# A change to a kernel

A Trainium2 kernel in raw Bass. Each change is traced through the code before it is run; then its result is given, and at the end why.

## The inputs

The reference program's inputs, by name, type and shape:

~~~text
x: float32 [8, 256, 512]
ctx_2048: float32 [8, 256, 512]
L0_xattn_ssm_kernel: float32 [32, 512]
L0_xattn_D: float32 [32]
L0_ffn_gate_up_packed: int32 [2816, 64]
L0_ffn_gate_up_scales: float16 [4, 2816]
L0_ffn_down_packed: int32 [512, 176]
L0_ffn_down_scales: float16 [11, 512]
~~~

## The kernel

This version passes the check below. Parts that the changes do not touch are left out, as marked.

~~~python
from contextlib import ExitStack
import concourse.bass as bass
from concourse import mybir
F32 = mybir.dt.float32
F16 = mybir.dt.float16
I32 = mybir.dt.int32
ALU = mybir.AluOpType
ACT = mybir.ActivationFunctionType
AX = mybir.AxisListType
RMAX = bass.bass_isa.ReduceOp.max
P = 128
EXPONENT = 0x7F800000
TINY = 1e-30
TAP_BITS = 13
CTX_BITS = 6
XLN_BITS = 11
W_BITS = 11
CODE_BITS = 14
H_BITS = 10
LN_EPS = 1e-5
RMS_EPS = 1e-6
def over(ap, *dims):
    return bass.AP(ap.tensor, ap.offset, [ap.ap[0], *dims])
class Chain:
    def __init__(self, eng, sem):
        self.eng, self.sem, self.base, self.n = eng, sem, 0, 0
    def __call__(self, ins):
        self.n += 1
        ins.then_inc(self.sem, 1)
        self.eng.wait_ge(self.sem, self.base + self.n)
    def enter(self, turn, per_turn):
        self.start, self.per = self.n, per_turn
        self.base, self.n = turn * per_turn + self.start, 0
    def leave(self, turns):
        assert self.n == self.per, (self.n, self.per)
        self.base, self.n = 0, self.start + turns * self.per
def xattn_ffn(nc, x, ctx, ssm_kernel, D, gate_up_packed, gate_up_scales, down_packed, down_scales, out):
    B, HD, L = x.shape
    H = ssm_kernel.shape[0]
    CH = HD // H
    GROUPS = 4
    HG = H // GROUPS
    TOK = HG * CH * B
    NT = TOK // P
    LB = L // P
    HC = CH * B
    ROWS = 12
    HW = ROWS * B
    NP_ = 4 * HC + HC // 2
    I = gate_up_packed.shape[0] // 2
    IT = I // P
    OT = 2 * IT
    PAD = P + L
    WG = gate_up_packed.shape[1]
    WD = down_packed.shape[1]
    assert TOK == 512 and CH == 8 and B == 8 and LB == 4 and NT == 4
    x_t = x.rearrange("b (t r) l -> t r b l", r=P // B)
    ctx_t = ctx.rearrange("b (t r) l -> t r b l", r=P // B)
    out_t = out.rearrange("b (t r) l -> t r b l", r=P // B)
    with ExitStack() as stack:
        def sb(name, shape, dt):
            return stack.enter_context(nc.sbuf_tensor(name, shape, dt))
        def sem(name):
            return stack.enter_context(nc.semaphore(name))
        xt = sb("xt", [P, 2, NT, L], F32)
        ct = sb("ct", [P, NT, L], F32)
# ... lines 67 to 87 left out
        sc = sb("sc", [P, 4 * OT + 4 * IT], F32)
# ... lines 89 to 98 left out
        CHUNK = 2 * L
# ... lines 100 to 106 left out
        LATE = 6 * P
# ... lines 108 to 114 left out
        psA = stack.enter_context(nc.psum_tensor("psA", [P, 4, 512], F32))
        psF = stack.enter_context(nc.psum_tensor("psF", [P, 4, 512], F32))
        toe_dram = nc.dram_tensor("toe_scratch", [H, 2 * PAD], F16, kind="Internal").ap()
        pow_dram = nc.dram_tensor("pow_scratch", [H], F32, kind="Internal").ap()
# ... lines 119 to 123 left out
        ctx_in = sem("ctx_in")
# ... lines 125 to 135 left out
        codes_ready = sem("codes_ready")
        whole_ready = sem("whole_ready")
        whi_ready = sem("whi_ready")
        wlo_ready = sem("wlo_ready")
# ... lines 140 to 158 left out
        xl_turned = sem("xl_turned")
# ... lines 160 to 171 left out
        DOWN_BLOCKS = ((0, 6), (6, IT))
        chunks = [(False, t, range(t, min(t + 2, OT))) for t in range(0, OT, 2)] \
            + [(True, t, range(*b)) for t in range(4) for b in DOWN_BLOCKS]
        NCH = len(chunks)
        BEFORE = 3
        EARLY = BEFORE + HG + 2
        AFTER = dict(zip(range(EARLY, NCH), (0, 2, 3, 4, 5, 6)))
        assert len(AFTER) == NCH - EARLY == 6
        def banks_of(c):
            return 2 * ((c if c < EARLY else AFTER[c] + 1) % 2)
        def staged(c):
            if c >= EARLY:
                return late_codes, late_whole, late_hi, late_lo, late_signs
            return codes[c % 2], whole[c % 2], w_hi[c % 2], w_lo[c % 2], signs
        def split_views(c, whole_c, parts):
            down, t0, part = chunks[c]
            n = len(part) * (P if down else L)
            if not down:
                return [v[:, 0:n] for v in (whole_c, *parts)]
            return [whole_c[:, 0:n].rearrange("p (w j e) -> p w j e", j=4, e=2)] \
                + [v[:, 0:n].rearrange("p (w e j) -> p w j e", j=4, e=2) for v in parts]
        block = stack.enter_context(nc.Block())
        @block.sync
        def _(sp):
            sp.dma_start(taps, ssm_kernel).then_inc(taps_in, 16)
            sp.dma_start(cst[0:H, 0:1], D.rearrange("(h a) -> h a", a=1)).then_inc(taps_in, 16)
            def load(dst, src, g, s):
                for t in range(NT):
                    sp.dma_start(dst[:, t, :], src[bass.ds(g * NT + t, 1)].rearrange("o r b l -> (o r) b l"))\
                        .then_inc(s, 16)
            sp.dma_start(gs_rows, gate_up_scales.rearrange("g (t o) -> (g t) o", o=P)).then_inc(scales_in, 16)
            sp.dma_start(ds_rows, down_scales.rearrange("g (t o) -> (g t) o", o=P)).then_inc(scales_in, 16)
            load(ct, ctx_t, 0, ctx_in)
            load(xt[:, 0], x_t, 0, x_in)
            sp.wait_ge(taps_ready, 1)
            sp.dma_start(toe_dram, pads.rearrange("p s n -> p (s n)")).then_inc(scratch_stored, 16)
            sp.dma_start(pow_dram.rearrange("(h a) -> h a", a=1), cst[0:H, 3:4]).then_inc(scratch_stored, 16)
            sp.dma_start(packed_gu, gate_up_packed.rearrange("(t o) w -> o t w", o=P)).then_inc(gu_in, 16)
            sp.wait_ge(scratch_stored, 32)
            sp.dma_start(kcol[:, :], bass.AP(pow_dram.tensor, 0, [[0, P], [1, H]])).then_inc(pow_in, 16)
            def load_toeplitz(n, par):
                row = toe_dram[bass.ds(n, 1)]
                sp.dma_start(toe[:, par], bass.AP(row.tensor, row.offset + 1, [[1, P], [PAD, 2], [1, L]]))\
                    .then_inc(toe_in[par], 16)
            for s in range(HG):
                if s >= 2:
                    sp.wait_ge(conv_done, s - 1)
                load_toeplitz(s, s % 2)
                if s == 0:
                    sp.dma_start(packed_d[:, :, :], down_packed.rearrange("(t o) w -> o t w", o=P)).then_inc(down_in, 16)
            def turn(g, first):
                sp.wait_ge(xl_turned, 4 * g + 4)
                load(ct, ctx_t, g + 1, ctx_in)
                for t in range(NT):
                    if not first:
                        sp.wait_ge(stored[t], 16 * g)
                    sp.dma_start(xt[:, bass.ds((g + 1) % 2, 1), t, :].rearrange("p a l -> p (a l)"),
                                 x_t[bass.ds((g + 1) * NT + t, 1)].rearrange("o r b l -> (o r) b l")).then_inc(x_in, 16)
                for s in range(HG):
                    sp.wait_ge(conv_done, 8 * g + 7 + s)
                    load_toeplitz(8 * g + 8 + s, s % 2)
            turn(0, True)
            with sp.Fori(1, GROUPS - 1) as g:
                turn(g, False)
        @block.gpsimd
        def _(pool):
            nc.gpsimd.memset(aT[0:H, 1:4, :], 0.0).then_inc(zeroed, 1)
            nc.gpsimd.memset(ident[:, :], 0.0).then_inc(pool_link, 1)
            nc.gpsimd.memset(identh[:, :], 0.0).then_inc(pool_link, 1)
            pool.wait_ge(pool_link, 2)
            for m in (ident, identh):
                nc.gpsimd.affine_select(out=m[:, :], in_=m[:, :], compare_op=ALU.not_equal, fill=1.0, base=0,
                                        pattern=[[-1, P]], channel_multiplier=1).then_inc(ident_made, 1)
            nc.gpsimd.memset(z[:, :, :, :], 0.0).then_inc(zeroed, 1)
            pool.wait_ge(scale_max, 1)
            nc.gpsimd.partition_all_reduce(cst[:, 6:8], cst[:, 4:6], P, RMAX).then_inc(scale_all, 1)
            def head(n, s):
                if not isinstance(n, int) or n:
                    pool.wait_ge(kv_lo, n)
                k = kT[:, 0, s, 0:HC]
                nc.gpsimd.tensor_tensor(
                    over(prod[:, 0:1], [NP_, LB], [HC, 4], [1, HC]), over(k, [HG * HW, LB], [0, 4], [1, HC]),
                    over(k, [HG * HW, LB], [B, 4], [1, HC]), ALU.mult)
                nc.gpsimd.tensor_tensor(
                    over(prod[:, 4 * HC:4 * HC + 1], [NP_, LB], [1, HC // 2]), over(k, [HG * HW, LB], [1, HC // 2]),
                    over(kT[:, 0, s, HC // 2:HC], [HG * HW, LB], [1, HC // 2]), ALU.mult).then_inc(prod_done, 1)
            def shape(c, v):
                down, t0, part = chunks[c]
                n = len(part) * (P if down else L)
                return v[:, 0:n].rearrange("p (g k) -> p g k", k=P) if down else \
                    v[:, 0:n].rearrange("p (t g k) -> p t g k", g=4, k=P)
            def scale_weights(c):
                down, t0, part = chunks[c]
                pool.wait_ge(codes_ready, c + 1)
                if down:
                    at = 4 * OT + 4 * part[0] + t0
                    by = over(sc[:, at:at + 1], [4, len(part)], [0, P])
                else:
                    by = over(sc[:, t0:t0 + 1], [1, len(part)], [OT, 4], [0, P])
                if c >= 2:
                    pool.wait_ge(wlo_ready, c - 1 if c < EARLY else c)
                nc.gpsimd.tensor_tensor(shape(c, staged(c)[1]), shape(c, staged(c)[0]), by, ALU.mult)\
                    .then_inc(whole_ready, 1)
            def low_weights(c):
                w, hi, lo = split_views(c, staged(c)[1], staged(c)[2:4])
                pool.wait_ge(whi_ready, c + 1)
                if c >= 2:
                    pool.wait_ge(w_turned, 2 * c - (2 if c < EARLY else 0))
                nc.gpsimd.tensor_tensor(lo, w, hi, ALU.subtract).then_inc(wlo_ready, 1)
            def low_products(n, par):
                pool.wait_ge(kv_hi, n + 1)
                nc.gpsimd.tensor_tensor(kv[:, par, 1, :], prod[:, :], kv[:, par, 0, :], ALU.subtract).then_inc(kv_lo, 1)
            pool.wait_ge(ctx_placed, 4)
            head(0, 0)
            pool.wait_ge(scales_ready, 1)
            scale_weights(0)
            scale_weights(1)
            low_weights(0)
            head(1, 1)
            scale_weights(2)
            low_weights(1)
            for s in range(HG):
                c = BEFORE + s
                scale_weights(c)
                if s + 2 < HG:
                    head(s + 2, s + 2)
                low_weights(c - 1)
            for c in range(BEFORE + HG, EARLY):
                scale_weights(c)
                low_weights(c - 1)
            low_weights(EARLY - 1)
            scale_weights(EARLY)
            low_weights(EARLY)
            pool.wait_ge(ctx_placed, 8)
            head(HG, 0)
            scale_weights(EARLY + 1)
            low_products(HG, 0)
            low_weights(EARLY + 1)
            for s in range(HG):
                c = EARLY + 2 + s
# ... lines 312 to 317 left out
                if c < NCH:
                    low_weights(c)
            with pool.Fori(1, GROUPS - 1) as g:
                pool.wait_ge(ctx_placed, 4 * g + 8)
                for s in range(HG):
                    head(8 * g + 8 + s, s)
        @block.vector
        def _(dve):
            link = Chain(dve, dve_link)
            V = nc.vector
            def col(i):
                return small[:, i, :]
            def rsqrt(v, r, a, hv):
                link(V.tensor_scalar(a.bitcast(I32), v.bitcast(I32), 1, None, ALU.logical_shift_right))
                link(V.tensor_scalar(r.bitcast(I32), a.bitcast(I32), -1.0, float(0x5F3759DF), ALU.mult, ALU.add))
                link(V.tensor_scalar(hv, v, -0.5, None, ALU.mult))
                for _ in range(3):
                    link(V.tensor_tensor(a, r, r, ALU.mult))
                    link(V.tensor_tensor(a, a, hv, ALU.mult))
                    link(V.scalar_tensor_tensor(r, a, 1.5, r, ALU.add, ALU.mult))
            def power(dst, src):
                link(V.tensor_scalar(dst, src, TINY, None, ALU.max))
                link(V.tensor_scalar(dst.bitcast(I32), dst.bitcast(I32), EXPONENT, None, ALU.bitwise_and))
            dve.wait_ge(taps_in, 32)
            dve.wait_ge(zeroed, 1)
            tp = [cst[0:H, i:i + 1] for i in range(4)]
            link(V.tensor_tensor(taps[:, 0:1], taps[:, 0:1], tp[0], ALU.add))
            link(V.tensor_reduce(tp[1], taps, AX.X, ALU.max, apply_absolute_value=True))
            power(tp[1], tp[1])
            link(V.reciprocal(tp[2], tp[1]))
# ... lines 348 to 351 left out
            V.tensor_tensor(pads[:, 1, P:PAD], taps, pads[:, 0, P:PAD], ALU.subtract).then_inc(taps_ready, 1)
            def ctx_powers(G):
                dve.wait_ge(ctx_in, 64 * G + 64)
                link(V.tensor_reduce(col(0), ct[:, :, :], AX.X, ALU.max, apply_absolute_value=True))
                power(col(1), col(0))
                link(V.reciprocal(col(2), col(1)))
                link(V.tensor_scalar(col(2), col(2), 2.0 ** CTX_BITS, None, ALU.mult))
            def scale_ctx(G, first):
                for t in range(NT):
                    if t == NT - 1 and not first:
                        dve.wait_ge(result_ready, 4 * G - 4)
                    src = ct[:, t, :].rearrange("p (n l) -> p n l", l=P)
                    dst = cn[:, t, :].rearrange("p (n l) -> p n l", l=P)[:, :, ::-1]
                    last = V.tensor_scalar(dst, src, col(2)[:, t:t + 1], None, ALU.mult)
                last.then_inc(ctx_scaled, 1)
            def moments():
                even, odd = stats[:, :, 1], stats[:, :, 4]
                V.tensor_tensor(col(12), even, odd, ALU.add)
                V.tensor_tensor(col(13), even, odd, ALU.subtract)
                link(V.tensor_tensor(col(4), stats[:, :, 2], stats[:, :, 5], ALU.add))
                V.tensor_scalar(col(12), col(12), 0.5, None, ALU.mult)
                V.tensor_tensor(col(13), col(13), col(13), ALU.mult)
                link(V.tensor_scalar(col(4), col(4), 1.0 / L, LN_EPS, ALU.mult, ALU.add))
                link(V.scalar_tensor_tensor(col(4), col(13), 0.25, col(4), ALU.mult, ALU.add))
                rsqrt(col(4), col(5), col(6), col(7))
            def prep_x(G, slot_x):
                dve.wait_ge(x_in, 64 * G + 64)
                for t in range(NT):
                    last = V.bn_stats(stats[:, t, :], slot_x(t))
                link(last)
                moments()
                link(V.tensor_tensor(col(5), col(5), col(1), ALU.mult))
                for t in range(NT):
                    last = V.tensor_scalar(qn[:, t, :], slot_x(t), col(12)[:, t:t + 1], col(5)[:, t:t + 1],
                                           ALU.subtract, ALU.mult)
                last.then_inc(q_scaled, 1)
            def back_powers(G):
                kg = kc[:, G:G + 1, :] if isinstance(G, int) else kc[:, bass.ds(G, 1), :]
                link(V.scalar_tensor_tensor(col(3), col(1), 2.0 ** -CTX_BITS, kg.rearrange("p a t -> p (a t)"),
                                            ALU.mult, ALU.mult))
            def split_low(n, par):
                dve.wait_ge(kv_hi, n + 1)
                V.tensor_tensor(kv[:, par, 1, :], prod[:, :], kv[:, par, 0, :], ALU.subtract).then_inc(kv_lo, 1)
            def terms(n, s, G):
                dve.wait_ge(conv_done, n + 1)
                if s == 0:
                    dve.wait_ge(q_placed, 4 * G + 4)
                yv, q = psA[:, 0, 0:1], qT[:, 0, s, 0:1]
                qd = qT[:, 0, s, B:B + 1]
                QS, ZS = HG * HW, 8 * HW
                V.tensor_tensor(over(z[:, 0, 0, 0:1], [ZS, LB], [HW, 3], [1, HC]),
                                over(psA[:, 0, HC:HC + 1], [512, LB], [HC, 3], [1, HC]),
                                over(qd, [QS, LB], [B, 3], [1, HC]), ALU.mult)
                V.tensor_tensor(over(z[:, 0, 3, 0:1], [ZS, LB], [HW + B, 4], [1, HC]),
                                over(yv, [512, LB], [HC, 4], [1, HC]),
                                over(q, [QS, LB], [0, 4], [1, HC]), ALU.mult)
                V.tensor_tensor(over(z[:, 0, 7, HC // 2:HC], [ZS, LB], [HC // 2, 2], [1, HC // 2]),
                                over(psA[:, 0, 4 * HC:4 * HC + 1], [512, LB], [0, 2], [1, HC // 2]),
                                over(q, [QS, LB], [HC // 2, 2], [1, HC // 2]), ALU.mult).then_inc(conv_used, 1)
            def sum_terms(n, s):
                dve.wait_ge(conv_used, n + 1)
                z8, tail = z[:, :, :, 0:HC], z[:, :, :, HC:HW]
                link(V.tensor_tensor(z8[:, :, 0:4], z8[:, :, 0:4], z8[:, :, 4:8], ALU.add))
                link(V.tensor_tensor(ze[:, :, :, :], tail[:, :, 4:6], tail[:, :, 6:8], ALU.add))
                link(V.tensor_tensor(z8[:, :, 0:2], z8[:, :, 0:2], z8[:, :, 2:4], ALU.add))
                link(V.tensor_tensor(ze[:, :, 0, :], ze[:, :, 0, :], ze[:, :, 1, :], ALU.add))
                a = aT[:, :, s * HC:(s + 1) * HC]
                link(V.tensor_tensor(a, z8[:, :, 0], z8[:, :, 1], ALU.add))
                V.tensor_tensor(a[:, :, 0:HC // 2], a[:, :, 0:HC // 2], ze[:, :, 0, :], ALU.add)\
                    .then_inc(head_summed, 1)
            def post(G, slot_x):
                for t in range(NT):
                    dve.wait_ge(back_turned, 4 * G + t + 1)
                    if t:
                        dve.wait_ge(x2_ready, 4 * G + t)
                    V.scalar_tensor_tensor(slot_x(t), psA[:, t, :], col(3)[:, t:t + 1], slot_x(t),
                                           ALU.mult, ALU.add).then_inc(x2_ready, 1)
                    if t:
                        V.bn_stats(stats[:, t - 1, :], slot_x(t - 1))
                dve.wait_ge(x2_ready, 4 * G + 4)
                V.memset(col(14), 0.0)
                link(V.bn_stats(stats[:, NT - 1, :], slot_x(NT - 1)))
                moments()
                link(V.tensor_scalar(col(5), col(5), 2.0 ** XLN_BITS, None, ALU.mult))
                for t in range(NT):
                    V.tensor_scalar(xf[:, t, :].rearrange("p (w j e) -> p w j e", j=4, e=2),
                                    slot_x(t).rearrange("p (w e j) -> p w j e", j=4, e=2),
                                    col(12)[:, t:t + 1], col(5)[:, t:t + 1],
                                    ALU.subtract, ALU.mult).then_inc(xf_ready, 1)
                for t in range(NT):
                    dve.wait_ge(xh_ready, 4 * G + t + 1)
                    V.tensor_tensor(xl[:, t, :], xf[:, t, :], xh[:, t, :], ALU.subtract).then_inc(xl_ready, 1)
            def scales_max():
                dve.wait_ge(scales_turned, 2)
                link(V.tensor_copy(sc[:, :], psF[:, 0, :].bitcast(F16)[:, 0:4 * OT + 4 * IT]))
                V.tensor_reduce(cst[:, 4:5], sc[:, 0:4 * OT], AX.X, ALU.max, apply_absolute_value=True)
                V.tensor_reduce(cst[:, 5:6], sc[:, 4 * OT:], AX.X, ALU.max,
                                apply_absolute_value=True).then_inc(scale_max, 1)
            def scales():
                dve.wait_ge(scale_all, 1)
# ... lines 452 to 464 left out
            def unpack(c):
                down, t0, part = chunks[c]
                if c >= EARLY:
                    dve.wait_ge(w_turned, 2 * c)
                elif c >= 2:
                    dve.wait_ge(whole_ready, c - 1)
                if down:
                    words = len(part) * P // 8
                    src = packed_d[:, t0, part[0] * P // 8:part[0] * P // 8 + words]
                else:
                    words = len(part) * WG
                    src = packed_gu[:, t0:t0 + len(part), :].rearrange("p t w -> p (t w)")
                c32 = staged(c)[0][:, 0:8 * words].bitcast(I32).rearrange("p (w j) -> p j w", j=4)
                sign = staged(c)[4][:, 0:4 * words].rearrange("p (j w) -> p j w", j=4)
                if c:
                    dve.wait_ge(codes_ready, c)
                for j in range(4):
                    shift = 9 - 4 * j
                    op = ALU.logical_shift_left if shift > 0 else ALU.logical_shift_right
                    V.tensor_scalar(c32[:, j, :], src, abs(shift), 0x0E000E00, op, ALU.bitwise_and)
                    last = V.tensor_scalar(sign[:, j, :], src, 12 - 4 * j, -0x7FFF8000,
                                           ALU.logical_shift_left, ALU.bitwise_and)
                link(last)
                V.tensor_tensor(c32, c32, sign, ALU.bitwise_or).then_inc(codes_ready, 1)
            def gated(N, p):
                par = p % 2
                dve.wait_ge(up_done, N + 1)
                dve.wait_ge(silu_done, N + 1)
                V.scalar_tensor_tensor(sg[:, par, :], psF[:, 2 * par + 1, :], cst[:, 13:14], sg[:, par, :],
                                       ALU.mult, ALU.mult).then_inc(h_ready, 1)
            def gated_low(N, p):
                dve.wait_ge(h_hi, N + 1)
                V.tensor_tensor(hT[:, p, 1, :], sg[:, p % 2, :], hT[:, p, 0, :], ALU.subtract).then_inc(h_lo, 1)
            def finish(g, t, slot_x):
                dve.wait_ge(y_squared, 4 * g + t + 1)
                v, r, a, hv = (col(i)[:, t:t + 1] for i in (8, 9, 10, 11))
                link(V.tensor_scalar(v, ss[:, t:t + 1], 1.0 / L, cst[:, 15:16], ALU.mult, ALU.add))
                rsqrt(v, r, a, hv)
                V.scalar_tensor_tensor(slot_x(t), y[:, t, :], r, slot_x(t), ALU.mult, ALU.add)\
                    .then_inc(result_ready, 1)
            def first_slot(t):
                return xt[:, 0, t, :]
# ... lines 507 to 516 left out
            for e in range(2):
                rows = slice(64 * e, 64 * e + 64)
                last = V.tensor_copy(kc[rows, :, :].rearrange("p a t -> p (a t)"), kcol[rows, e::2])
            link(last)
            back_powers(0)
            unpack(2)
            dve.wait_ge(zeroed, 2)
            for s in range(HG):
                terms(s, s, 0)
                if s + 1 < HG:
                    split_low(s + 1, (s + 1) % 2)
                unpack(BEFORE + s)
                sum_terms(s, s)
            dve.wait_ge(down_in, 16)
            for c in range(BEFORE + HG, EARLY):
                unpack(c)
            post(0, first_slot)
            unpack(EARLY)
            def turn(g, first):
                def slot(k):
                    return lambda t: xt[:, bass.ds(k % 2, 1), t, :].rearrange("p a l -> p (a l)")
                this_slot, next_slot = slot(g), slot(g + 1)
                N, n = IT * g, HG * (g + 1)
                ctx_powers(g + 1)
                if not first:
                    finish(g - 1, NT - 1, next_slot)
                scale_ctx(g + 1, first)
                gated(N, 0)
                gated_low(N, 0)
                prep_x(g + 1, next_slot)
                back_powers(g + 1)
                gated(N + 1, 1)
                gated_low(N + 1, 1)
                if first:
                    unpack(EARLY + 1)
                else:
                    split_low(n, 0)
                gated(N + 2, 2)
                for s in range(HG):
                    if first and EARLY + 2 + s < NCH:
                        unpack(EARLY + 2 + s)
                    if first:
                        gated_low(N + s + 2, s + 2)
                    terms(n + s, s, g + 1)
                    if not first:
                        if s + 1 < HG:
                            split_low(n + s + 1, (s + 1) % 2)
                        gated_low(N + s + 2, s + 2)
                    sum_terms(n + s, s)
                    gated(N + s + 3, s + 3)
                gated_low(N + IT - 1, IT - 1)
                post(g + 1, next_slot)
                for t in range(NT - 1):
                    finish(g, t, this_slot)
            turn(0, True)
            with dve.Fori(1, GROUPS - 1) as g:
                link.enter(g - 1, LINKS)
                turn(g, False)
                link.leave(GROUPS - 2)
            last = GROUPS - 1
            finish(last - 1, NT - 1, lambda t: xt[:, (last - 1) % 2, t, :])
            for p in range(IT):
                gated(IT * last + p, p)
                gated_low(IT * last + p, p)
            for t in range(NT):
                finish(last, t, lambda t: xt[:, last % 2, t, :])
        @block.scalar
        def _(act):
            S = nc.scalar
            def copy(dst, src):
                return S.activation(dst, src, ACT.Copy)
            def turn_in(dst, turned, placed, G):
                for b in range(LB):
                    act.wait_ge(turned, 4 * G + b + 1)
                    src = psA[:, b, :].rearrange("p (h c) -> p h c", h=HG)
                    copy(dst[:, b, :, 0:HC], src)
                    copy(dst[:, b, :, HC:HW], src[:, :, 0:HC // 2]).then_inc(placed, 1)
            def split_high(n, par):
                act.wait_ge(prod_done, n + 1)
                if not isinstance(n, int) or n >= 2:
                    act.wait_ge(conv_done, n - 1)
                copy(kv[:, par, 0, :], prod[:, :]).then_inc(kv_hi, 1)
            def silu(N, p):
                par = p % 2
                act.wait_ge(gate_done, N + 1)
                if p >= 2:
                    act.wait_ge(h_lo, N - 1)
                S.activation(sg[:, par, :], psF[:, 2 * par, :], ACT.Silu, scale=cst[:, 12:13]).then_inc(silu_done, 1)
            def high(N, p):
                act.wait_ge(h_ready, N + 1)
                copy(hT[:, p, 0, :], sg[:, p % 2, :]).then_inc(h_hi, 1)
            def rows_high(G):
                for t in range(NT):
                    act.wait_ge(xf_ready, 4 * G + t + 1)
                    copy(xh[:, t, :], xf[:, t, :]).then_inc(xh_ready, 1)
            def rows_in(G):
                for b in range(LB):
                    act.wait_ge(xl_turned, 4 * G + b + 1)
                    copy(xlT[:, :, b, :], psA[:, b, :].bitcast(F16).rearrange("p (s t) -> p s t", s=2))\
                        .then_inc(xl_placed, 1)
            UNIT_BANK = [2, 3, 0, 1]
            def take_y(g, t):
                act.wait_ge(y_done, 4 * g + t + 1)
                copy(y[:, t, :], psF[:, UNIT_BANK[t], :]).then_inc(bank_left, 1)
                act.wait_ge(bank_left, 2 * NCH + 4 * g + t + 1)
                S.activation(junk[:, :], y[:, t, :], ACT.Square, accum_out=ss[:, t:t + 1]).then_inc(y_squared, 1)
            def store(g, t, src):
                act.wait_ge(result_ready, 4 * g + t + 1)
                act.dma_start(out_t[bass.ds(g * NT + t, 1)].rearrange("o r b l -> (o r) b l"), src).then_inc(stored[t], 16)
            def high_weights(c):
                w, hi = split_views(c, staged(c)[1], (staged(c)[2],))
                act.wait_ge(whole_ready, c + 1)
                if c >= 2:
                    act.wait_ge(w_turned, 2 * c - (2 if c < EARLY else 0))
                copy(hi, w).then_inc(whi_ready, 1)
            def place(c):
                down, t0, part = chunks[c]
                for i in range(2):
                    act.wait_ge(w_turned, 2 * c + i + 1)
                    bank = psF[:, banks_of(c) + i, :].bitcast(F16)
                    if down:
                        copy(wd[:, i, part[0]:part[-1] + 1, t0 * P:(t0 + 1) * P],
                             bank[:, 0:len(part) * P].rearrange("p (b o) -> p b o", o=P)).then_inc(bank_left, 1)
                    else:
                        n = len(part) * P
                        copy(wgu[:, :, 2 * i:2 * i + 2, t0 * P:t0 * P + n],
                             bank[:, 0:4 * n].rearrange("p (s k o) -> p s k o", s=2, k=2)).then_inc(bank_left, 1)
            turn_in(kT, ctx_turned, ctx_placed, 0)
            split_high(0, 0)
            turn_in(qT, q_turned, q_placed, 0)
            high_weights(0)
            high_weights(1)
            place(0)
            split_high(1, 1)
            high_weights(2)
            place(1)
            for s in range(HG):
                c = BEFORE + s
                if s + 2 < HG:
                    high_weights(c)
                    split_high(s + 2, s % 2)
                else:
                    high_weights(c)
                place(c - 1)
            for c in range(BEFORE + HG, EARLY):
                high_weights(c)
                place(c - 1)
            place(EARLY - 1)
            rows_high(0)
            rows_in(0)
            high_weights(EARLY)
            def turn(g, first):
                N, n = IT * g, HG * (g + 1)
                if not first:
                    store(g - 1, NT - 1, xt[:, bass.ds((g + 1) % 2, 1), NT - 1, :].rearrange("p a l -> p (a l)"))
                silu(N, 0)
                high(N, 0)
                if first:
                    place(EARLY)
                turn_in(kT, ctx_turned, ctx_placed, g + 1)
                silu(N + 1, 1)
                high(N + 1, 1)
                split_high(n, 0)
                if first:
                    high_weights(EARLY + 1)
                silu(N + 2, 2)
                high(N + 2, 2)
                if first:
                    place(EARLY + 1)
                turn_in(qT, q_turned, q_placed, g + 1)
                if not first:
                    split_high(n + 1, 1)
                for s in range(HG):
                    c = EARLY + 2 + s
                    if first:
                        if s + 1 < HG:
                            split_high(n + s + 1, (s + 1) % 2)
                        if c < NCH:
                            high_weights(c)
                        silu(N + 3 + s, 3 + s)
                    else:
                        silu(N + 3 + s, 3 + s)
                        if s + 2 < HG:
                            split_high(n + s + 2, s % 2)
                    high(N + 3 + s, 3 + s)
                    if first and c < NCH:
                        place(c)
                take_y(g, 0)
                take_y(g, 1)
                rows_high(g + 1)
                take_y(g, 2)
                rows_in(g + 1)
                for t in range(NT - 1):
                    store(g, t, xt[:, bass.ds(g % 2, 1), t, :].rearrange("p a l -> p (a l)"))
                take_y(g, 3)
            turn(0, True)
            with act.Fori(1, GROUPS - 1) as g:
                turn(g, False)
            last = GROUPS - 1
            store(last - 1, NT - 1, xt[:, (last - 1) % 2, NT - 1, :])
            for p in range(IT):
                silu(IT * last + p, p)
                high(IT * last + p, p)
            for t in range(NT):
                take_y(last, t)
                if t:
                    store(last, t - 1, xt[:, last % 2, t - 1, :])
            store(last, NT - 1, xt[:, last % 2, NT - 1, :])
            act.wait_ge(scratch_stored, 32)
            for t in range(NT):
                act.wait_ge(stored[t], 16 * GROUPS)
        @block.tensor
        def _(pe):
            T = nc.tensor
            def turn_rows(src, G, ready, turned, placed_need):
                pe.wait_ge(ready, G + 1)
                for b in range(LB):
                    if placed_need is not None:
                        pe.wait_ge(placed_need[0], placed_need[1](b))
                    for t in range(NT):
                        last = T.transpose(psA[:, b, t * P:(t + 1) * P], src[:, t, b * P:(b + 1) * P], ident[:, :])
                    last.then_inc(turned, 1)
            def convolve(n, s, G):
                par = s % 2
                pe.wait_ge(toe_in[par], 8 * n + 16 - 8 * par)
                pe.wait_ge(kv_lo, n + 1)
                if s:
                    pe.wait_ge(conv_used, n)
                for l in range(LB):
                    if s == 0:
                        pe.wait_ge(q_placed, 4 * G + l + 1)
                    for m in range(l + 1):
                        for i, (a, b) in enumerate(((0, 0), (1, 0), (0, 1))):
                            last = T.matmul(psA[:, l, 0:NP_], toe[:, par, a, (l - m) * P:(l - m + 1) * P],
                                            kv[:, par, b, m * NP_:(m + 1) * NP_],
                                            start=(m == 0 and i == 0), stop=(m == l and i == 2))
                last.then_inc(conv_done, 1)
            def turn_back(G):
                pe.wait_ge(head_summed, 8 * G + 8)
                for t in range(NT):
                    for b in range(LB):
                        last = T.transpose(psA[:, t, b * P:(b + 1) * P], aT[:, b, t * P:(t + 1) * P], ident[:, :])
                    last.then_inc(back_turned, 1)
            def turn_split(G):
                pe.wait_ge(x2_ready, 4 * G + 4)
                pe.wait_ge(xl_ready, 4 * G + 4)
                for b in range(LB):
                    bank = psA[:, b, :].bitcast(F16)
                    for s, src in enumerate((xh, xl)):
                        for t in range(NT):
                            last = T.transpose(bank[:, s * TOK + t * P:s * TOK + (t + 1) * P],
                                               src[:, t, b * P:(b + 1) * P], identh[:, :])
                    last.then_inc(xl_turned, 1)
            PARTS = ((0, 0), (1, 0), (0, 1))
            def pair(N, g, p):
                par = p % 2
                if p == 0:
                    pe.wait_ge(xl_placed, 4 * g + 4)
                    pe.wait_ge(bank_left, 2 * EARLY if isinstance(g, int) and g == 0 else 2 * NCH + 4 * g)
                elif p >= 2:
                    pe.wait_ge(h_ready, N - 1)
                if isinstance(g, int) and g == 0 and p and p - 1 in AFTER.values():
                    c = EARLY + sorted(AFTER.values()).index(p - 1)
                    pe.wait_ge(bank_left, 2 * c + 2)
                for which, done in ((0, gate_done), (1, up_done)):
                    c0 = which * I + p * P
                    for k in range(LB):
                        for i, (a, b) in enumerate(PARTS):
                            last = T.matmul(psF[:, 2 * par + which, :], wgu[:, a, k, c0:c0 + P], xlT[:, b, k, :],
                                            start=(k == 0 and i == 0), stop=(k == LB - 1 and i == 2))
                    last.then_inc(done, 1)
            UNIT_BANK = [2, 3, 0, 1]
            def unit(g, t):
                if t == 0:
                    pe.wait_ge(h_ready, 11 * g + 10)
                for p in range(IT):
                    if t == 0:
                        pe.wait_ge(h_lo, 11 * g + p + 1)
                    for i, (a, b) in enumerate(PARTS):
                        last = T.matmul(psF[:, UNIT_BANK[t], :], hT[:, p, b, t * P:(t + 1) * P], wd[:, a, p, :],
                                        start=(p == 0 and i == 0), stop=(p == IT - 1 and i == 2))
                last.then_inc(y_done, 1)
            def turn_weights(c):
                down, t0, part = chunks[c]
                pe.wait_ge(wlo_ready, c + 1)
                if c >= EARLY:
                    pe.wait_ge(bank_left, 2 * c)
                    if AFTER[c]:
                        pe.wait_ge(h_ready, AFTER[c])
                elif c >= 2:
                    pe.wait_ge(bank_left, 2 * c - 2)
                parts = staged(c)[2:4]
                for i in range(2):
                    bank = psF[:, banks_of(c) + i, :].bitcast(F16)
                    if down:
                        for b in range(len(part)):
                            last = T.transpose(bank[:, b * P:(b + 1) * P], parts[i][:, b * P:(b + 1) * P], identh[:, :])
                    else:
                        at = 0
                        for src in parts:
                            for k in (2 * i, 2 * i + 1):
                                for t in range(len(part)):
                                    last = T.transpose(bank[:, at:at + P],
                                                       src[:, t * L + k * P:t * L + (k + 1) * P], identh[:, :])
                                    at += P
                    last.then_inc(w_turned, 1)
            pe.wait_ge(ident_made, 2)
            pe.wait_ge(scales_in, 32)
            scale_bank = psF[:, 0, :].bitcast(F16)
            T.transpose(scale_bank[:, 0:4 * OT], gs_rows, identh[0:4 * OT, 0:4 * OT]).then_inc(scales_turned, 1)
            T.transpose(scale_bank[:, 4 * OT:4 * OT + 4 * IT], ds_rows, identh[0:4 * IT, 0:4 * IT])\
                .then_inc(scales_turned, 1)
            turn_rows(cn, 0, ctx_scaled, ctx_turned, None)
            turn_rows(qn, 0, q_scaled, q_turned, (ctx_placed, lambda b: b + 1))
            convolve(0, 0, 0)
            turn_weights(0)
            turn_weights(1)
            for s in range(1, HG):
                convolve(s, s, 0)
                turn_weights(BEFORE - 2 + s)
            for c in range(BEFORE - 2 + HG, EARLY - 1):
                turn_weights(c)
            turn_back(0)
            turn_weights(EARLY - 1)
            turn_split(0)
            def turn(g, first):
                pair(11 * g, g, 0)
                if first:
                    turn_weights(EARLY)
                turn_rows(cn, g + 1, ctx_scaled, ctx_turned, (xl_placed, lambda b: 4 * g + 4))
                pair(11 * g + 1, g, 1)
                pair(11 * g + 2, g, 2)
                if first:
                    turn_weights(EARLY + 1)
                turn_rows(qn, g + 1, q_scaled, q_turned, (ctx_placed, lambda b: 4 * g + 5 + b))
                for s in range(HG):
                    if first and s and EARLY + 1 + s < NCH:
                        turn_weights(EARLY + 1 + s)
                    convolve(8 * g + 8 + s, s, g + 1)
                    pair(11 * g + 3 + s, g, 3 + s)
                unit(g, 0)
                turn_back(g + 1)
                unit(g, 1)
                unit(g, 2)
                turn_split(g + 1)
                unit(g, 3)
            turn(0, True)
            with pe.Fori(1, GROUPS - 1) as g:
                turn(g, False)
            last_group = GROUPS - 1
            for p in range(IT):
                pair(IT * last_group + p, last_group, p)
            for t in range(NT):
                unit(last_group, t)
LINKS = 132
_INS = ['x', 'ctx_2048', 'L0_xattn_ssm_kernel', 'L0_xattn_D', 'L0_ffn_gate_up_packed', 'L0_ffn_gate_up_scales',
        'L0_ffn_down_packed', 'L0_ffn_down_scales']
_OUTS = [((8, 256, 512), 'float32')]
def kernel(**inputs):
    import numpy as _np
    import concourse.bacc as _bacc
    from concourse import mybir as _mybir
    from concourse.bass_utils import run_bass_kernel_spmd as _run
    nc = _bacc.Bacc("TRN2", target_bir_lowering=False, num_devices=1)
    arrays, args = {}, []
    for name in _INS:
        a = _np.ascontiguousarray(inputs[name])
        arrays[f"in_{name}_dram"] = a
        args.append(nc.dram_tensor(f"in_{name}_dram", a.shape, _mybir.dt.from_np(a.dtype), kind="ExternalInput").ap())
    for i, (shape, dtype) in enumerate(_OUTS):
        dt = _mybir.dt.from_np(_np.dtype(dtype))
        args.append(nc.dram_tensor(f"out_{i}_dram", shape, dt, kind="ExternalOutput").ap())
# ... lines 889 to 892 left out
~~~

## The check

Each version is built for the chip and then run in the instruction-level simulator with its race detector on. The run must end, and the outputs must be finite and agree with the reference within bounds. A version can fail by a data race, a semaphore race, a deadlock, NaN or inf, wrong values, a read of memory that it has not written, or a refusal by the build. The simulator fills memory that was never written with NaN and refuses most reads of bytes that still belong to an earlier tile. The race detector takes semaphore waits and drains, with what follows from them, as order. Queue order serves between TensorE's matmuls and transposes, except in the row-tile case below; on another engine it does not order a compute instruction's write after an earlier compute instruction's read, whatever the distance. It also counts as data races, when nothing orders them, two engines on one PSUM bank and 32-partition quadrant, reads included; two matmuls from different row tiles of one tiling mode into one bank and quadrant; and two Pool instructions in which different Q7 cores both read or both write the same 16 partitions, the cores being counted from each operand's start partition. A wait on an engine's compute instruction covers its earlier compute instructions. Most reads of SBUF or PSUM bytes last written under another tensor's name are refused, padding included.

## Change 1, to the kernel above

~~~diff
--- before.py
+++ after.py
@@ -220,13 +220,16 @@
                 if s == 0:
                     sp.dma_start(packed_d[:, :, :], down_packed.rearrange("(t o) w -> o t w", o=P)).then_inc(down_in, 16)
             def turn(g, first):
-                sp.wait_ge(xl_turned, 4 * g + 4)
-                load(ct, ctx_t, g + 1, ctx_in)
-                for t in range(NT):
+                def load_x(t):
                     if not first:
                         sp.wait_ge(stored[t], 16 * g)
                     sp.dma_start(xt[:, bass.ds((g + 1) % 2, 1), t, :].rearrange("p a l -> p (a l)"),
                                  x_t[bass.ds((g + 1) * NT + t, 1)].rearrange("o r b l -> (o r) b l")).then_inc(x_in, 16)
+                load_x(0)
+                sp.wait_ge(xl_turned, 4 * g + 4)
+                load(ct, ctx_t, g + 1, ctx_in)
+                for t in range(1, NT):
+                    load_x(t)
                 for s in range(HG):
                     sp.wait_ge(conv_done, 8 * g + 7 + s)
                     load_toeplitz(8 * g + 8 + s, s % 2)
@@ -291,11 +294,11 @@
             scale_weights(2)
             low_weights(1)
             for s in range(HG):
-                c = BEFORE + s
-                scale_weights(c)
+                if s + 1 < HG:
+                    low_products(s + 1, (s + 1) % 2)
                 if s + 2 < HG:
                     head(s + 2, s + 2)
-                low_weights(c - 1)
+                low_weights(BEFORE + s - 1)
             for c in range(BEFORE + HG, EARLY):
                 scale_weights(c)
                 low_weights(c - 1)
@@ -328,12 +331,14 @@
             def col(i):
                 return small[:, i, :]
             def rsqrt(v, r, a, hv):
-                link(V.tensor_scalar(a.bitcast(I32), v.bitcast(I32), 1, None, ALU.logical_shift_right))
-                link(V.tensor_scalar(r.bitcast(I32), a.bitcast(I32), -1.0, float(0x5F3759DF), ALU.mult, ALU.add))
-                link(V.tensor_scalar(hv, v, -0.5, None, ALU.mult))
+                V.tensor_scalar(hv, v, -0.5, None, ALU.mult)
+                link(V.tensor_scalar(r.bitcast(I32), v.bitcast(I32), -0.5, float(0x5F3759DF), ALU.mult, ALU.add))
                 for _ in range(3):
-                    link(V.tensor_tensor(a, r, r, ALU.mult))
-                    link(V.tensor_tensor(a, a, hv, ALU.mult))
+                    if v.shape[1] == 1:
+                        link(V.scalar_tensor_tensor(a, r, hv, r, ALU.mult, ALU.mult))
+                    else:
+                        link(V.tensor_tensor(a, r, r, ALU.mult))
+                        link(V.tensor_tensor(a, a, hv, ALU.mult))
                     link(V.scalar_tensor_tensor(r, a, 1.5, r, ALU.add, ALU.mult))
             def power(dst, src):
                 link(V.tensor_scalar(dst, src, TINY, None, ALU.max))
@@ -419,7 +424,7 @@
                 link(V.tensor_tensor(a, z8[:, :, 0], z8[:, :, 1], ALU.add))
                 V.tensor_tensor(a[:, :, 0:HC // 2], a[:, :, 0:HC // 2], ze[:, :, 0, :], ALU.add)\
                     .then_inc(head_summed, 1)
-            def post(G, slot_x):
+            def post(G, slot_x, between=None):
                 for t in range(NT):
                     dve.wait_ge(back_turned, 4 * G + t + 1)
                     if t:
@@ -431,6 +436,8 @@
                 dve.wait_ge(x2_ready, 4 * G + 4)
                 V.memset(col(14), 0.0)
                 link(V.bn_stats(stats[:, NT - 1, :], slot_x(NT - 1)))
+                if between:
+                    between()
                 moments()
                 link(V.tensor_scalar(col(5), col(5), 2.0 ** XLN_BITS, None, ALU.mult))
                 for t in range(NT):
@@ -523,8 +530,6 @@
             dve.wait_ge(zeroed, 2)
             for s in range(HG):
                 terms(s, s, 0)
-                if s + 1 < HG:
-                    split_low(s + 1, (s + 1) % 2)
                 unpack(BEFORE + s)
                 sum_terms(s, s)
             dve.wait_ge(down_in, 16)
@@ -532,25 +537,23 @@
                 unpack(c)
             post(0, first_slot)
             unpack(EARLY)
-            def turn(g, first):
-                def slot(k):
-                    return lambda t: xt[:, bass.ds(k % 2, 1), t, :].rearrange("p a l -> p (a l)")
-                this_slot, next_slot = slot(g), slot(g + 1)
+            def slot(g):
+                if isinstance(g, int):
+                    return lambda t: xt[:, g % 2, t, :]
+                return lambda t: xt[:, bass.ds(g % 2, 1), t, :].rearrange("p a l -> p (a l)")
+            def gate_up(g, first):
                 N, n = IT * g, HG * (g + 1)
-                ctx_powers(g + 1)
-                if not first:
-                    finish(g - 1, NT - 1, next_slot)
                 scale_ctx(g + 1, first)
                 gated(N, 0)
                 gated_low(N, 0)
-                prep_x(g + 1, next_slot)
-                back_powers(g + 1)
-                gated(N + 1, 1)
-                gated_low(N + 1, 1)
                 if first:
                     unpack(EARLY + 1)
-                else:
+                prep_x(g + 1, slot(g + 1))
+                gated(N + 1, 1)
+                if not first:
                     split_low(n, 0)
+                back_powers(g + 1)
+                gated_low(N + 1, 1)
                 gated(N + 2, 2)
                 for s in range(HG):
                     if first and EARLY + 2 + s < NCH:
@@ -565,21 +568,27 @@
                     sum_terms(n + s, s)
                     gated(N + s + 3, s + 3)
                 gated_low(N + IT - 1, IT - 1)
-                post(g + 1, next_slot)
-                for t in range(NT - 1):
-                    finish(g, t, this_slot)
-            turn(0, True)
+            def down(g, more):
+                post(g + 1, slot(g + 1), lambda: finish(g, 0, slot(g)))
+                finish(g, 1, slot(g))
+                finish(g, 2, slot(g))
+                if more:
+                    ctx_powers(g + 2)
+                finish(g, 3, slot(g))
+            ctx_powers(1)
+            gate_up(0, True)
             with dve.Fori(1, GROUPS - 1) as g:
                 link.enter(g - 1, LINKS)
-                turn(g, False)
+                down(g - 1, True)
+                gate_up(g, False)
                 link.leave(GROUPS - 2)
             last = GROUPS - 1
-            finish(last - 1, NT - 1, lambda t: xt[:, (last - 1) % 2, t, :])
+            down(last - 1, False)
             for p in range(IT):
                 gated(IT * last + p, p)
                 gated_low(IT * last + p, p)
             for t in range(NT):
-                finish(last, t, lambda t: xt[:, last % 2, t, :])
+                finish(last, t, slot(last))
         @block.scalar
         def _(act):
             S = nc.scalar
@@ -641,6 +650,16 @@
                         n = len(part) * P
                         copy(wgu[:, :, 2 * i:2 * i + 2, t0 * P:t0 * P + n],
                              bank[:, 0:4 * n].rearrange("p (s k o) -> p s k o", s=2, k=2)).then_inc(bank_left, 1)
+            def scale_weights(c):
+                down, t0, part = chunks[c]
+                act.wait_ge(codes_ready, c + 1)
+                act.wait_ge(wlo_ready, c - 1)
+                for i, t in enumerate(part):
+                    for k in range(4):
+                        block = slice(i * L + k * P, i * L + (k + 1) * P)
+                        last = S.activation(staged(c)[1][:, block], staged(c)[0][:, block], ACT.Copy,
+                                            scale=sc[:, k * OT + t:k * OT + t + 1])
+                last.then_inc(whole_ready, 1)
             turn_in(kT, ctx_turned, ctx_placed, 0)
             split_high(0, 0)
             turn_in(qT, q_turned, q_placed, 0)
@@ -649,15 +668,14 @@
             place(0)
             split_high(1, 1)
             high_weights(2)
-            place(1)
             for s in range(HG):
                 c = BEFORE + s
+                place(c - 2)
+                scale_weights(c)
+                high_weights(c)
                 if s + 2 < HG:
-                    high_weights(c)
                     split_high(s + 2, s % 2)
-                else:
-                    high_weights(c)
-                place(c - 1)
+            place(BEFORE + HG - 2)
             for c in range(BEFORE + HG, EARLY):
                 high_weights(c)
                 place(c - 1)
@@ -665,18 +683,20 @@
             rows_high(0)
             rows_in(0)
             high_weights(EARLY)
-            def turn(g, first):
+            def slot(g, t):
+                if isinstance(g, int):
+                    return xt[:, g % 2, t, :]
+                return xt[:, bass.ds(g % 2, 1), t, :].rearrange("p a l -> p (a l)")
+            def gate_up(g, first):
                 N, n = IT * g, HG * (g + 1)
-                if not first:
-                    store(g - 1, NT - 1, xt[:, bass.ds((g + 1) % 2, 1), NT - 1, :].rearrange("p a l -> p (a l)"))
                 silu(N, 0)
                 high(N, 0)
                 if first:
                     place(EARLY)
                 turn_in(kT, ctx_turned, ctx_placed, g + 1)
                 silu(N + 1, 1)
+                split_high(n, 0)
                 high(N + 1, 1)
-                split_high(n, 0)
                 if first:
                     high_weights(EARLY + 1)
                 silu(N + 2, 2)
@@ -701,27 +721,31 @@
                     high(N + 3 + s, 3 + s)
                     if first and c < NCH:
                         place(c)
+            def down(g):
                 take_y(g, 0)
                 take_y(g, 1)
+                store(g, 0, slot(g, 0))
                 rows_high(g + 1)
                 take_y(g, 2)
                 rows_in(g + 1)
-                for t in range(NT - 1):
-                    store(g, t, xt[:, bass.ds(g % 2, 1), t, :].rearrange("p a l -> p (a l)"))
+                store(g, 1, slot(g, 1))
+                store(g, 2, slot(g, 2))
                 take_y(g, 3)
-            turn(0, True)
+                store(g, 3, slot(g, 3))
+            gate_up(0, True)
             with act.Fori(1, GROUPS - 1) as g:
-                turn(g, False)
+                down(g - 1)
+                gate_up(g, False)
             last = GROUPS - 1
-            store(last - 1, NT - 1, xt[:, (last - 1) % 2, NT - 1, :])
+            down(last - 1)
             for p in range(IT):
                 silu(IT * last + p, p)
                 high(IT * last + p, p)
             for t in range(NT):
                 take_y(last, t)
                 if t:
-                    store(last, t - 1, xt[:, last % 2, t - 1, :])
-            store(last, NT - 1, xt[:, last % 2, NT - 1, :])
+                    store(last, t - 1, slot(last, t - 1))
+            store(last, NT - 1, slot(last, NT - 1))
             act.wait_ge(scratch_stored, 32)
             for t in range(NT):
                 act.wait_ge(stored[t], 16 * GROUPS)
@@ -834,12 +858,12 @@
             for s in range(1, HG):
                 convolve(s, s, 0)
                 turn_weights(BEFORE - 2 + s)
-            for c in range(BEFORE - 2 + HG, EARLY - 1):
+            turn_weights(BEFORE - 2 + HG)
+            turn_back(0)
+            for c in range(BEFORE - 1 + HG, EARLY):
                 turn_weights(c)
-            turn_back(0)
-            turn_weights(EARLY - 1)
             turn_split(0)
-            def turn(g, first):
+            def gate_up(g, first):
                 pair(11 * g, g, 0)
                 if first:
                     turn_weights(EARLY)
@@ -854,21 +878,24 @@
                         turn_weights(EARLY + 1 + s)
                     convolve(8 * g + 8 + s, s, g + 1)
                     pair(11 * g + 3 + s, g, 3 + s)
+            def down(g):
                 unit(g, 0)
                 turn_back(g + 1)
                 unit(g, 1)
                 unit(g, 2)
                 turn_split(g + 1)
                 unit(g, 3)
-            turn(0, True)
+            gate_up(0, True)
             with pe.Fori(1, GROUPS - 1) as g:
-                turn(g, False)
+                down(g - 1)
+                gate_up(g, False)
             last_group = GROUPS - 1
+            down(last_group - 1)
             for p in range(IT):
                 pair(IT * last_group + p, last_group, p)
             for t in range(NT):
                 unit(last_group, t)
-LINKS = 132
+LINKS = 108
 _INS = ['x', 'ctx_2048', 'L0_xattn_ssm_kernel', 'L0_xattn_D', 'L0_ffn_gate_up_packed', 'L0_ffn_gate_up_scales',
         'L0_ffn_down_packed', 'L0_ffn_down_scales']
 _OUTS = [((8, 256, 512), 'float32')]
~~~

### Trace

1. Diff, in order.
 - SP: `load_x(0)` moves ahead of the `xl_turned` wait; touches `xt` slot (g+1)%2 tile 0, `stored[0]`, `x_in`.
 - Pool loop: `scale_weights(3..10)` goes; `low_products(s+1)` comes in (`kv`, `prod`, `kv_lo`).
 - `rsqrt`: the shift goes, `hv` is unlinked, a fused form serves [P,1].
 - `post` gains `between`. DVE drops `split_low` in the prologue.
 - DVE, ACT and PE `turn` becomes `gate_up`/`down`, with the loop rotated.
 - ACT: new `scale_weights` for 3..10 (`codes`, `whole`, `sc`, `whole_ready`). `place` and `split_high` move.
 - PE: `turn_back(0)` moves before weights 10. `LINKS` 132 to 108.

2. Constants. TOK = HG·8·8 = 512 gives HG = 8. The pair counts use 11, so IT = 11 and OT = 22. Chunks 0..10 are gate/up and 11..18 are down; NCH = 19, EARLY = 13, which fits the assert of 6.

3. SP. Can group 0's `x_in` count be mixed with the fifth load? In turn 0 SP has already waited for `conv_done` 6 in the toeplitz loop. `convolve(0)` needs `q_placed`, which needs `prep_x(0)`, which needed `x_in` 64. For g = 1, `stored[0]` 16 means that group 0's tile 0 is out, and turn 0's last `conv_done` 14 implies that group 1's x was consumed. The slot and the count are both ordered. ACT's `store(0, 0, ...)` in `down(0)` does not need the new load, so no cycle forms.

4. `rsqrt`. `hv` and the new `r` both read `v` and write different columns. The link on `r` waits on a later DVE instruction, which covers `hv`. Multiplying the bits by -0.5 replaces a shift and a negation; at most half a unit is lost before fp32 rounding of a seed that three Newton steps refine. For [P,1], `scalar_tensor_tensor(a, r, hv, r, mult, mult)` gives r·hv·r, the same product, and `hv` is a legal pointer scalar. The values hold.

5. `LINKS`. Wide `rsqrt`: 1 + 9 = 10; narrow: 1 + 6 = 7. `moments`: 3 + 10 = 13. `post`: 1 + 13 + 1 = 15. Four `finish`: 4·8 = 32. `ctx_powers`: 5. `prep_x`: 1 + 13 + 1 = 15. `back_powers`: 1. Eight `sum_terms`: 40. The sum is 108, equal to the constant, so the assert passes.

6. `kv_lo` now comes from DVE (n = 0), Pool (1..15), then DVE (16 on). Can two engines' increments cross? `low_products(1)` waits `kv_hi` 2, from `split_high(1)`, which waits `prod_done` 2, from `head(1)`, which waits `kv_lo` 1. At 16, `split_low` waits `kv_hi` 17, hence `head(16)`, hence `kv_lo` 16. Each handover is chained. `head(s+2)` overwrites `prod` only after `kv_lo` s+2. The `kv` slot is covered by `conv_done` in `split_high`.

7. ACT `scale_weights` operands. `sc[:, k*OT+t]` is the same scale that Pool's `[1,len],[OT,4]` pattern picks, and block i·L + k·P matches. `codes_ready` 4 follows `unpack(3)`, itself behind `whole_ready` 2, hence behind `scales_ready`; `sc` is ordered. The scale is a [P,1] pointer, which the Trainium skill's "ScalarE: Activation LUTs" page gives as an operand of ACTIVATE. Chunks 3..10 are all gate/up, so the missing down branch is not needed.

8. Deadlock in the prologue? Take s = 4.
 - ACT runs `place(5)`, needing turn 5 after `convolve(4)`; `scale(7)` needs `wlo_ready` 6 (Pool trip 3) and `codes_ready` 8 (DVE trip 4).
 - `split_high(6)` needs `head(6)` (Pool trip 4), which needs `low_products(5)`, which needs `split_high(5)` (ACT trip 3).
 - `convolve(4)` needs `kv_lo` 5 from Pool trip 3.
 Every edge points back. At the tail, `turn_back(0)` needs `head_summed` 8; `sum_terms(7)` follows `unpack(10)`, needing `whole_ready` 9. No cycle.

9. `whole_ready` is now incremented by Pool (0,1,2), ACT (3..10), and Pool again (11 on). First handover: ACT `scale_weights(3)` waits `wlo_ready` 2, from `low_weights(1)`, which Pool issues after `scale_weights(2)`; also ACT's `high_weights(2)` waits `whole_ready` 3. That one is ordered.

10. Second handover: is Pool's `scale_weights(11)` after ACT's `scale_weights(10)`? Its waits are `codes_ready` 12 and `wlo_ready` 10.
 - `wlo_ready` 10 is `low_weights(9)`, which waits `whi_ready` 10, ACT's `high_weights(9)` on trip 6. ACT's `scale_weights(10)` is on trip 7, after `place(8)`.
 - `codes_ready` 12 is DVE's `unpack(11)`: `dve.wait_ge(whole_ready, c - 1)` = 10, met by `scale_weights(9)`. It also needs `down_in` and `codes_ready` 11.
 - `sum_terms(7)` and `terms(7)` ahead of it need `conv_done` 8. `convolve(7)` needs `kv_lo` 8 and `conv_used` 7, and follows turn 7; none needs chunk 10 scaled.
 - Pool's last trip has only `low_weights(9)`; `low_products` stops at 7.
 Nothing orders the two.

11. Consequence. With `whole_ready` at 10, both ACT's increment for chunk 10 and Pool's for chunk 11 can raise it to 11. Two waits ask for 11: ACT's `act.wait_ge(whole_ready, c + 1)` in `high_weights(10)` and DVE's `unpack(12)`. If Pool is first, `unpack(12)` may write `codes[0]` while ACT's eight activations still read it. Before the change every increment came from Pool in order.

12. Does another line in front of `unpack(12)` repair this? `codes_ready` 12 comes from DVE itself, and `down_in` from SP. The increments stay unordered whatever the timing, since eight activations against `unpack(11)` plus one Pool op is only a matter of speed.

13. Remaining places. `w_turned` and `bank_left` keep one incrementing engine each. `post`'s `between` touches columns 8..11, not 4..7 or 12..13. `ctx_powers(g+2)` needs the ctx load after `xl_turned`, which follows `xl_ready` in the preceding `post`. These close.

14. Forecast. The fault is the unordered pair of increments of `whole_ready` at the ACT-to-Pool handover, chunks 10 and 11. It exists on every schedule as a missing order and is met in the prologue. The data race on `codes[0]` follows only through that ambiguous wait, so a semaphore race is expected first.

Verdict before the run: it fails with a semaphore race (chance of passing: 7 in 100).

### Result

The version failed with a semaphore race.

~~~text
SemaphoreRace: Pool (I-363) increments semaphore 122:whole_ready from 11 to 12 and is not ordered after Activation (I-2532)'s wait for it >= 11, which can be met by Activation (I-2530) (incremented it to 11) and also by this update: on hardware the wait may pass after either.
~~~

## Trying a fix

Steps 9 to 11 found this: Pool's I-363 is `scale_weights(11)`, raising `whole_ready` from 11 to 12; Activation's I-2530 is `scale_weights(10)`, raising it to 11, and I-2532 is `high_weights(10)`, waiting for 11. Pool's handover to chunk 11 lacks a wait on ACT.

~~~diff
--- before.py
+++ after.py
@@ -300,4 +300,5 @@
                     head(s + 2, s + 2)
                 low_weights(BEFORE + s - 1)
+            pool.wait_ge(whi_ready, BEFORE + HG)
             for c in range(BEFORE + HG, EARLY):
                 scale_weights(c)
~~~

`whi_ready` 11 comes from `high_weights(10)`, behind ACT's wait and behind its increment to 11. Pool's next increment is therefore ordered for both that wait and the one in `unpack(12)`. ACT needs `wlo_ready` 9 and turn 8, both fed before Pool stops, and `unpack(10)` needs only `whole_ready` 9, so no cycle forms. The link count is unchanged. A second fault in the rotated loop is the remaining risk. Chance of passing: 85 in 100.

The patched version passed the check.

The run confirms the one added wait cures the fault; it ran in the simulator, not on a chip. Pool may no longer scale chunk 11 beside ACT's `high_weights(10)`. By the rule below, waiting for `whole_ready` 11 there would also order the increments and leave that overlap possible; this was not run. "lacks a wait on ACT" is too broad: `low_weights(9)` already waits `whi_ready` 10, one short. "needs only `whole_ready` 9" is false: `unpack(10)` also waits `codes_ready` 10.

## Why change 1 failed

The message reports an increment that could meet a wait and is not ordered after it. Such an increment must be ordered after that wait, or after the increments that the wait counted; Pool's was ordered after neither. Before the change Pool alone incremented `whole_ready`, in its own order, so every wait on it was protected.

A chip could be harmed (not run): with Pool first, 11 would let `unpack(12)` overwrite `codes[0]` while ACT reads it, and `high_weights(10)` read `whole[0]` before its writes are known complete.

The trace in hindsight. The forecast was right. Steps 10 and 11 decided it and hold. The `LINKS` sum of 108 in step 5 recounts correctly. Step 6's split of `kv_lo` between DVE (n = 0) and Pool up to 15 rests partly on left-out lines, namely the DVE start and Pool's later loop. The results settle the handover at chunk 11. The follow-on race on `codes[0]` in step 11 is not shown by a run; the patched version removes its cause through the same added wait.

To carry over. When part of a semaphore's increments moves to another engine, check each handover, to the other engine and back: each increment by the engine that takes over must be ordered after every earlier wait that it could meet, or after the increments which that wait counted. In the patched version Pool's increment for chunk 11 is not ordered after DVE's wait for 11 in `unpack(12)`, and need not be, since ACT's increment to 11 comes before it.
